# A change to a kernel

A Trainium2 kernel in raw Bass. Each change is traced through the code before it is run; then its result is given, and at the end why.

## The inputs

From the reference program:

~~~python
kernel_name = 'mk_recurrent_d1_jaxref_r8_0b3c7f'
~~~

The reference program's inputs, by name, type and shape:

~~~text
L0_attn_hidden_states: float32 [2, 1024, 512]
L0_attn_Wq: float32 [4096, 512]
L0_attn_Wk: float32 [1024, 512]
L0_attn_Wv: float32 [1024, 512]
L0_attn_Wo: float32 [512, 4096]
L0_attn_Wg: float32 [4096, 512]
L0_attn_Win: float32 [32, 512]
L0_attn_dt_bias: float32 [32]
L0_attn_A_log_bias: float32 [32]
L0_attn_gnorm_w: float32 [128]
L0_ffn_gate: float32 [8, 16]
L0_ffn_kernel: float32 [512, 512]
L0_ffn_bias: float32 [512]
L0_ffn_lora_A: float32 [16, 32, 512]
L0_ffn_lora_B: float32 [16, 512, 32]
L0_ffn_lora_A_shared: float32 [32, 512]
L0_ffn_lora_B_shared: float32 [512, 32]
~~~

## The kernel

This version passes the check below. Parts that the changes do not touch are left out, as marked.

~~~python
from contextlib import ExitStack
import numpy as np
import concourse.bass as bass
from concourse import mybir
from concourse.alu_op_type import AluOpType as ALU
ACT = mybir.ActivationFunctionType
F32 = mybir.dt.float32
F32R = mybir.dt.float32r
P = 128
BATCH, SEQ, HID = 2, 1024, 512
HEADS, GROUPS, D = 32, 8, 128
R = HEADS // GROUPS
KT = HID // P
C = 128
CH = SEQ // C
UNIT = 512
CU = UNIT // C
STEPS = GROUPS * CH
# ... lines 19 to 21 left out
KERN = 4
QGKV, WO = 10, 4
SLABS = QGKV + WO
STREAM = KERN + GROUPS * SLABS
# ... lines 26 to 34 left out
def after(k):
    return k + 2
def fin_done(k):
    return after(k) + CH
def build(nc, x, wstream, kern, win, lora_a, lora_b, shared_a, shared_b, gate, dt_bias, a_log, gnorm,
          bias, cos_t, sin_t, cos_n, sin_n, consts, out):
    ctx = ExitStack()
    with ctx:
        def sb(name, cols, dt=F32, rows=P):
            return ctx.enter_context(nc.sbuf_tensor(name, [rows, cols], dt))
        def sem(name):
            return ctx.enter_context(nc.semaphore(name))
        gl_dram = nc.dram_tensor("gate_layer", (BATCH * SEQ, HID), F32, kind="Internal").ap()
# ... lines 48 to 54 left out
        q32 = sb("q32", 2 * R * UNIT)
# ... lines 56 to 63 left out
        ahead = sb("ahead", 2 * CH * R)
# ... lines 65 to 81 left out
        gcb = sb("gcb", 512)
        sg = sb("sg", 512)
        tq = sb("tq", 512)
        tr = sb("tr", 512)
# ... lines 86 to 102 left out
        q_v = q32[:, :].rearrange("p (u h t) -> p u h t", u=2, h=R)
# ... lines 104 to 106 left out
        def chunk_of(v, s):
            return v[:, s // CU, :, (s % CU) * C:(s % CU + 1) * C]
        def heads(t):
            return t.rearrange("p (h t) -> p h t", h=R)
        ahead_v = ahead[:, :].rearrange("p (k c h) -> p k c h", k=2, c=CH)
        scal_v = scal[:, :].rearrange("p (k c h) -> p k c h", k=2, c=CH)
        NEG, W = range(2)
        DT, CD = range(2)
        neg_all, w_all, dt_all, cd_all = [scal_all[:, i * 256:(i + 1) * 256] for i in range(4)]
        xt = [acc[:, i * 512:(i + 1) * 512] for i in range(CH)]
        xn = [gb[:, i * 512:(i + 1) * 512] for i in range(2)]
        la = s32[:, 0:NT * 512].rearrange("p (t i) -> p t i", t=NT)
        lb = q32[:, 0:NT * 512].rearrange("p (t o) -> p t o", t=NT)
        mix = eg[:, :].rearrange("p (t m) -> p t m", t=NT)
        win32 = k32[:, :]
        bsh = gcb[RANK:2 * RANK, :]
        biasB = st32[:, :]
        ash = kv32[:, 0:P].rearrange("p (k r) -> p k r", k=KT)
        gateP = kv32[:, P:P + NT * LB].rearrange("p (t b) -> p t b", t=NT)
        delta = kv32[:, P + 16:P + 48]
        dtbB = kv32[:, P + 48:P + 80]
        expA = kv32[:, P + 80:P + 112]
        dtT = [q32[0:HEADS, 2048 + i * 512:2560 + i * 512] for i in range(2)]
        soft = [q32[:, 3072 + i * 256:3328 + i * 256] for i in range(3)]
        stats = small[:, 0:12].rearrange("p (i c) -> p i c", i=2)
        mv = small[:, 12:16].rearrange("p (i c) -> p i c", i=2)
        rstd = small[:, 16:18]
        eps_ln = small[:, 20:21]
        eps_rms = small[:, 21:22]
        SK, SA, SB, SX = QGKV, 8, 4, 2
        cst_in = sem("cst_in")
        x_in = [sem(f"x_in{i}") for i in range(CH)]
        lora_in = sem("lora_in")
        small_in = sem("small_in")
        raw_in = [sem(f"raw_in{i}") for i in range(RING)]
        gb_in = [sem(f"gb_in{i}") for i in range(2)]
# ... lines 143 to 148 stand in the diff
                    "oproj_half")
        (pe_s, pe_q, pe_o, pe_y, pe_kv, pe_cs, pe_ss, pe_kt, pe_g, pe_oh) = pe_sems = [
            sem("pe_" + n) for n in pe_names]
        act_names = ("vs_hi", "s_hi", "w_hi", "expg", "decay", "q_hi", "ysq", "ysq_hi", "v32", "v_hi", "kn_hi",
                     "ln_ss", "rms", "kt_hi", "y_hi", "exp_gate", "ln_gate", "sigm")
        (a_vsh, a_sh, a_wh, a_eg, a_dec, a_qh, a_y2, a_y2h, a_v, a_vh, a_knh, a_ln, a_r, a_kth, a_yh,
         a_e, a_u, a_sg) = act_sems = [sem("act_" + n) for n in act_names]
        dve_names = ("scal", "negg", "s_decayed", "vs_lo", "s_lo", "rope", "w_lo", "acc", "krope", "k32",
                     "v_lo", "kn_lo", "state", "kt_lo", "ysq_lo", "ygated", "gclamp")
        (v_scal, v_neg, v_sf, v_vsl, v_sl, v_rope, v_wl, v_acc, v_kr, v_k, v_vl, v_knl, v_st,
         v_ktl, v_y2l, v_yg, v_gc) = dve_sems = [sem("dve_" + n) for n in dve_names]
        pool_names = ("mask", "qsum", "q_lo", "q_decayed", "gated_rms", "y_lo", "silu")
        (g_mask, g_q, g_ql, g_qe, g_t, g_yl, g_silu) = pool_sems = [sem("pool_" + n) for n in pool_names]
        ln_stat, ln_mv, ln_lnv, ln_rstd, ln_xn, ln_tr, ln_xh, ln_xl = [
            sem("ln_" + n) for n in ("stat", "mv", "lnv", "rstd", "xn", "tr", "xh", "xl")]
        p0 = {n: sem("p0_" + n) for n in (
            "win_hi", "win_lo", "shared_hi", "ash_lo", "shared_lo", "mix", "logits", "logits_sb", "logits_t", "a_eff", "b_eff", "ab_hi", "ab_lo",
            "z", "abs", "u", "w", "ln_w", "d", "rd", "lr", "lru", "tiny", "soft", "dt", "exp_a", "g",
            "cum", "cum_sb", "neg_cum", "last", "rows_sb", "chunk_decay", "rest", "exp_rest", "w_state")}
        ax_pe, ax_hi, ax_lo, gl_pe, gl_z, gl_c, gl_e, gl_u, gl_s, gl_g = [
            sem("gl_" + n) for n in ("ax", "ax_hi", "ax_lo", "pe", "z", "clamp", "exp", "ln", "sigm", "gated")]
        fin_m, fin_a, fin_early = sem("fin_mul"), sem("fin_add"), sem("fin_add_early")
        block = ctx.enter_context(nc.Block())
        def early_tiles(s):
            return {5: [0], 6: [1, 2], 7: [3]}.get(s, [])
        o_late = [(QGKV + h, h) for h in (2, 3)]
        def replaced(s, last):
            if s == 0:
                return [(QGKV + h, h) for h in (0, 1)]
            if 2 <= s < CH - 1 and not last:
                return [(2 * (s - 2) + i, WO + 2 * (s - 2) + i) for i in range(2)]
            return []
        def prologue_order():
            return list(enumerate(first_slabs))
# ... lines 183 to 189 stand in the diff
        k_cum = gb[:, 768:1024]
        rest = gb[:, 0:256]
        def a_cat(w):
            return w[:, SA * 512:(SA + 2) * 512].rearrange("p (m r) -> p m r", r=2 * RANK)
        def a_shared(w):
            return a_cat(w)[:, :, RANK:2 * RANK].rearrange("p (k q) r -> p k q r", q=LB)
        def b_shared(w):
            return w[RANK:2 * RANK, SB * 512:(SB + LB) * 512].rearrange("p (q o) -> p q o", q=LB)
        ash_all = ash.unsqueeze(2).to_broadcast([P, KT, LB, RANK])
        bsh_all = bsh.unsqueeze(1).to_broadcast([RANK, LB, HID])
        p0_const = sem("p0_const")
        ones_done = sem("ones_done")
        passed = sem("passed")
        def x_hi(f, act, b, i):
            act.wait_ge(ln_tr, after(b * CH + i))
            f(xh_v[:, :, i * C:(i + 1) * C], [pS, pY][i % 2][:, :].rearrange("p (k t) -> p k t", k=KT), ACT.Copy
              ).then_inc(ln_xh, 1)
        def credit(eng, sems):
            for s_ in sems:
                eng.sem_inc(s_, 1)
        @block.sync
        def _(sp):
            for dst, src in ((cst[:, :], consts[:, 0:4 * P]), (cosT[:, :], cos_t), (sinT[:, :], sin_t),
                             (cosN[:, :], cos_n), (sinN[:, :], sin_n), (gnc[:, :], gnorm)):
                sp.dma_start(dst, src).then_inc(cst_in, 16)
            def tile_back(b, tiles):
                for i in tiles:
                    rows = bass.ds((b * CH + i) * P, P)
                    sp.dma_start(q32[:, i * 512:(i + 1) * 512], gl_dram[rows, :]).then_inc(fin_in[i], 16)
                    sp.dma_start(s32[:, i * 512:(i + 1) * 512], x[rows, :]).then_inc(fin_in[i], 16)
            def decay_rows(c, T, row):
                if c > 0:
                    sp.wait_ge(a_eg, after(T + c - 2))
                    sp.wait_ge(g_mask, after(T + c - 2))
                sp.dma_start(gb[:, (c % 2) * 512:(c % 2 + 1) * 512],
                             cum_rows[bass.ds(row, 1), :].to_broadcast([P, R * C])).then_inc(gb_in[c % 2], 16)
            def slab_load(n, slot, back, src):
                if back:
                    sp.wait_ge(v_wl, after(n - back))
                sp.dma_start(raw[:, slot * 512:(slot + 1) * 512], src).then_inc(raw_in[slot], 16)
            def steps(b, g, last):
                T = b * STEPS + g * CH
                N = b * STREAM + KERN + g * SLABS + QGKV
                row = b * (CH * GROUPS) + g
                for s in range(CH):
                    ms = [m for _, m in (replaced(0, last) + o_late if s == 0 else []) + replaced(s + 1, last)]
                    if s > 0:
                        decay_rows(s + 1, T, row + (s + 1) * GROUPS if s < CH - 1 else row + 1
                                   ) if not (last and s == CH - 1) else None
                    for m in ms:
                        slab_load(N + m, SLOT[m], BACK[m], wstream[bass.ds((g * SLABS + QGKV + m) * P, P), :])
                    if s == 0:
                        decay_rows(1, T, row + GROUPS)
            with sp.Fori(0, BATCH) as b:
                def x_tile(i):
                    sp.wait_ge(fin_m, fin_done(b * CH + i - CH))
# ... lines 246 to 253 stand in the diff
                        (fin_early, after(b * CU - 1)),
                        (out_safe[0], after(b - 1))):
                    sp.wait_ge(s_, value)
                    sp.sem_inc(passed, 1)
                for dst, src in (
                        (bsh, shared_b), (ash, shared_a.rearrange("p (k r) -> p k r", k=KT)),
                        (gateP, gate[bass.ds(b * P, P), :].rearrange("p (t b) -> p t b", t=NT)),
                        (delta, consts[:, 4 * P:4 * P + RANK]),
                        (win32, win), (biasB, bias.to_broadcast([P, HID])),
                        (dtbB, dt_bias.to_broadcast([P, HEADS])),
                        (expA, a_log.to_broadcast([P, HEADS]))):
# ... lines 265 to 277 stand in the diff
                order = prologue_order()
                first_load(order[0:4])
                gate_layer_out(range(CH - 2))
                first_load(order[4:8])
                sp.wait_ge(p0["rows_sb"], b + 1)
                for k in range(2):
                    sp.dma_start(cum_dram[bass.ds((b * 2 + k) * P, P), :], eg[:, k * P:(k + 1) * P]
                                 ).then_inc(cum_out, 16)
                gate_layer_out(range(CH - 2, CH))
                sp.wait_ge(cum_out, (b + 1) * 32)
                sp.sem_inc(passed, 1)
                sp.wait_ge(p0["w_state"], b + 1)
                decay_rows(0, b * STEPS, b * (CH * GROUPS))
                first_load(order[8:10])
                steps(b, 0, False)
                with sp.Fori(1, GROUPS - 1) as g:
# ... lines 294 to 300 stand in the diff
                    sp.wait_ge(pe_y, done)
                    sp.sem_inc(passed, 1)
                    sp.wait_ge(g_t, done)
                    sp.sem_inc(passed, 1)
                    tile_back(b, range(half * CU, (half + 1) * CU))
            for s_ in out_safe:
                sp.wait_ge(s_, after(BATCH - 1))
        @block.tensor
        def _(pe):
            credit(pe, pe_sems + [ln_tr, ax_pe, gl_pe])
            def mm(o, l, r, start, stop):
                return nc.tensor.matmul(o, l, r, start=start, stop=stop)
            def mm3(o, lh_, ll_, rh_, rl_, start, stop):
                mm(o, lh_, rh_, start, False)
                mm(o, lh_, rl_, False, False)
                return mm(o, ll_, rh_, False, stop)
            def scores(t):
                pe.wait_ge(a_qh, after(t)); pe.wait_ge(g_ql, after(t))
                pe.wait_ge(a_kth, after(t)); pe.wait_ge(v_ktl, after(t))
                pe.wait_ge(v_sf, after(t - 1))
                mm3(pS[:, :], kth[:, :], ktl[:, :], qh[:, :], ql[:, :], True, True).then_inc(pe_s, 1)
            def project(bank, k, usb, h_sem, task):
                for kt in range(KT):
                    cols = slice(k * 512 + kt * P, k * 512 + (kt + 1) * P)
                    tok = slice(usb * UNIT, (usb + 1) * UNIT)
                    last = mm3(bank[:, :], wh[:, cols], wl[:, cols], xh_v[:, kt, tok], xl_v[:, kt, tok],
                               kt == 0, kt == KT - 1)
                last.then_inc(h_sem, 1)
            def queries(p, h, usb, n):
                if n is not None:
                    pe.wait_ge(v_wl, after(n))
                pe.wait_ge(v_rope, after(p - 1))
                project(pQ, 2 * h, usb, pe_q, p)
            def gates(p, h, usb, n):
                if n is not None:
# ... lines 336 to 386 left out
            def steps(b, g, first, last):
                T = b * STEPS + g * CH
                N = b * STREAM + KERN + g * SLABS + QGKV
                for s in range(CH):
                    t = T + s
                    ahead = not (last and s >= CU)
                    usb = 1 if s < CU else 0
                    if not (first and s == 0):
                        scores(t)
                    if ahead:
                        queries(t + CU, s % CU, usb, None if s < CU else N + WO + 2 * (s - CU))
# ... lines 398 to 408 left out
                    if ahead:
                        gates(t + CU, s % CU, usb, None if s < CU else N + WO + 2 * (s - CU) + 1)
                if last:
                    output(T + CH - 1, None)
            with pe.Fori(0, BATCH) as b:
# ... lines 414 to 424 left out
                def logits(half):
                    if half == 0:
                        pe.wait_ge(p0["win_lo"], b + 1)
                    pe.wait_ge(ln_xl, after(b * CH + half * CU + CU - 1))
# ... lines 429 to 434 left out
                def lora_matrices():
                    pe.wait_ge(lora_in, (b + 1) * 32)
                    pe.wait_ge(p0["mix"], b + 1)
                    for kt in range(KT):
                        for t in range(NT):
                            last = mm(pQ[:, kt * P:(kt + 1) * P], la[:, t, kt * P:(kt + 1) * P], mix[:, t, :],
                                      t == 0, t == NT - 1)
                    last.then_inc(p0["a_eff"], 1)
                    for t in range(NT):
                        last = mm(pG[:, :], mix[:, t, :], lb[:, t, :], t == 0, t == NT - 1)
                    last.then_inc(p0["b_eff"], 1)
                def lora_rows(q):
                    if q == 0:
                        pe.wait_ge(p0["ab_hi"], b + 1); pe.wait_ge(p0["ab_lo"], b + 1)
                        pe.wait_ge(p0["shared_lo"], b + 1)
                    pe.wait_ge(ln_xl, after(b * CH + 2 * q + 1))
                    bank = [pC, pZ][q % 2]
                    if q >= 2:
                        pe.wait_ge(ax_lo, after(b * LB + q - 2))
                    for kt in range(KT):
                        cols = slice(SA * 512 + (kt * LB + q) * 64, SA * 512 + (kt * LB + q + 1) * 64)
                        tok = slice(q * 256, (q + 1) * 256)
                        last = mm3(bank[0:64, 0:256], wh[:, cols], wl[:, cols], xh_v[:, kt, tok],
                                   xl_v[:, kt, tok], kt == 0, kt == KT - 1)
                    last.then_inc(ax_pe, 1)
                def gate_layer(i):
                    gate_layer_kernel(i)
                    gate_layer_lora(i)
                def gate_layer_kernel(i):
                    n = b * CH + i
                    if i == 0:
                        pe.wait_ge(v_wl, after(b * STREAM + KERN - 1))
                    if i >= 2:
                        pe.wait_ge(gl_z, after(n - 2))
                    tok = slice(i * C, (i + 1) * C)
                    bank = gl_bank[i % 2]
                    for kt in range(KT):
                        w = slice((SK + kt) * 512, (SK + kt + 1) * 512)
                        mm3(bank[:, :], xh_v[:, kt, tok], xl_v[:, kt, tok], wh[:, w], wl[:, w], kt == 0, False)
                def gate_layer_lora(i):
                    bank = gl_bank[i % 2]
                    pe.wait_ge(ax_lo, after(b * LB + i // 2))
                    a = slice(SX * 512 + i * C, SX * 512 + (i + 1) * C)
                    w = slice((SB + i // 2) * 512, (SB + i // 2 + 1) * 512)
                    mm3(bank[:, :], wh[0:64, a], wl[0:64, a], wh[0:64, w], wl[0:64, w], False, True
                        ).then_inc(gl_pe, 1)
                x_transpose(0)
# ... lines 482 to 489 stand in the diff
                lora_rows(0)
                gate_layer_lora(0)
                gate_layer_lora(1)
                logits(0)
                x_transpose(6)
                lora_rows(1)
                gate_layer(2)
                gate_layer(3)
                x_transpose(7)
                lora_rows(2)
                gate_layer(4)
                logits(1)
                gate_layer(5)
                pe.wait_ge(p0["logits_sb"], b + 1)
                pe.sem_inc(passed, 1)
                for c in range(CH):
                    last = nc.tensor.transpose(pQ[:, c * HEADS:(c + 1) * HEADS],
                                               dtT[c // CU][:, (c % CU) * C:(c % CU + 1) * C],
                                               ident[0:HEADS, 0:HEADS])
                last.then_inc(p0["logits_t"], 1)
                lora_rows(3)
                gate_layer(6)
                gate_layer(7)
                pe.wait_ge(p0["g"], b + 1)
                mm(pC[:, 0:256], tri, gb[:, 512:768], True, True).then_inc(p0["cum"], 1)
                base, P0 = b * STREAM + KERN, b * STEPS
                pe.wait_ge(gl_z, after(b * CH + CH - 2))
                keys_values(P0, 0, base + nth(9))
                pe.wait_ge(p0["cum_sb"], b + 1)
                mm(pY[:, 0:256], sel, k_cum, True, True)
                for k in range(2):
                    last = nc.tensor.transpose(pS[:, k * P:(k + 1) * P], k_cum[:, k * P:(k + 1) * P], ident)
                last.then_inc(p0["last"], 1)
                for h in range(R):
                    queries(P0 + h, h, 0, base + nth(2 * h))
# ... lines 525 to 532 left out
        def _(act):
            credit(act, act_sems + [ln_lnv, ln_rstd, ln_xh, ax_hi, gl_e, gl_u, gl_s])
# ... lines 535 to 560 left out
            def exp_cum(c, par, T):
                act.wait_ge(gb_in[par % 2], 8 * T + 16 * (par // 2 + 1))
# ... lines 563 to 593 left out
                act.wait_ge(pe_s, after(c - 1))
                f(kth[:, :], pK[:, 256:384], ACT.Copy).then_inc(a_kth, 1)
            def rms(t):
                act.wait_ge(pe_ss, after(t))
                f(yw[:, :], pZ[:, :], ACT.Ln, scale=1.0 / D, bias=eps_rms).then_inc(a_ln, 1)
                act.wait_ge(a_ln, after(t))
                f(yw[:, :], yw[:, :], ACT.Exp, scale=-0.5).then_inc(a_r, 1)
            def y_hi(t):
                act.wait_ge(v_yg, after(t))
                act.wait_ge(pe_o, after(t - 1))
                f(yh[:, :], yw[:, :], ACT.Copy).then_inc(a_yh, 1)
            def sigmoid(pre, sig, sems, k, ready, free):
                e_, u_, s_ = sems
                act.wait_ge(ready, after(k))
                if free is not None:
                    act.wait_ge(free[0], after(free[1]))
                f(sig[:, :], pre[:, :], ACT.Exp, scale=-1.0).then_inc(e_, 1)
                act.wait_ge(e_, after(k))
                f(sig[:, :], sig[:, :], ACT.Ln, bias=1.0).then_inc(u_, 1)
                act.wait_ge(u_, after(k))
                f(sig[:, :], sig[:, :], ACT.Exp, scale=-1.0).then_inc(s_, 1)
            def gate_sigmoid(p):
                sigmoid(gcb, sg, (a_e, a_u, a_sg), p, v_gc, (g_silu, p - 1))
            def next_decay(c, par, T, b, g):
                exp_cum(c, par, T)
                if par == CH:
                    act.wait_ge(v_neg, after(b * GROUPS + g + 1))
                decay(c, par % CH)
            def steps(b, g, last):
                T = b * STEPS + g * CH
                N = b * STREAM + KERN + g * SLABS + QGKV
                for s in range(CH):
                    t = T + s
                    new = replaced(s, last)
                    nxt = not (last and s == CH - 1)
# ... lines 629 to 648 stand in the diff
                            act.wait_ge(pe_oh, after(T - 1))
                        elif s == CH - 2:
                            act.wait_ge(pe_kv, after(t + 1))
                        else:
                            act.wait_ge(pe_g, after(t + CU - 2))
                        for k, m in new:
                            w_hi(b, g, N, m, k)
                    rms(t)
                    if nxt:
                        keys_t_hi(t + 1)
                        keys_hi(t + 1)
                        state_values(t + 1, (s + 1) % CH)
                    y_hi(t)
                    if s == 0:
                        act.wait_ge(pe_o, after(T - 1))
                        for k, m in o_late:
                            w_hi(b, g, N, m, k)
            with act.Fori(0, BATCH) as b:
                act.wait_ge(cst_in, 6 * 16)
                act.wait_ge(p0_const, 1)
                base, P0 = b * STREAM + KERN, b * STEPS
                def tile_rstd(i):
                    n = b * CH + i
                    act.wait_ge(ln_mv, after(n))
                    f(rstd[:, i % 2:i % 2 + 1], mv[:, i % 2, 1:2], ACT.Ln, bias=eps_ln).then_inc(ln_lnv, 1)
                    act.wait_ge(ln_lnv, after(n))
                    f(rstd[:, i % 2:i % 2 + 1], rstd[:, i % 2:i % 2 + 1], ACT.Exp, scale=-0.5).then_inc(ln_rstd, 1)
                def tile_sigmoid(i):
                    n = b * CH + i
                    sigmoid(gl_pre[i % 2], gl_sig[i % 2], (gl_e, gl_u, gl_s), n, gl_c,
                            (gl_g, n - 2) if i >= 2 else None)
                def rows_hi(q):
                    act.wait_ge(ax_pe, after(b * LB + q))
                    f(wh[0:64, SX * 512 + q * 256:SX * 512 + (q + 1) * 256], [pC, pZ][q % 2][0:64, 0:256],
                      ACT.Copy).then_inc(ax_hi, 1)
# ... lines 684 to 696 left out
                for k in range(KERN):
                    w_hi_at(b * STREAM + k, k, USES[k] * 16 * b + 16, SK + k)
# ... lines 699 to 726 left out
                act.sem_inc(passed, 1)
# ... lines 728 to 768 left out
                act.wait_ge(g_q, after(P0 + CU - 1))
# ... lines 770 to 776 left out
        def _(dve):
            credit(dve, dve_sems + [ln_stat, ln_mv, ln_xn, ln_xl, ax_lo, gl_z, gl_c, fin_early])
            dve.sem_inc(fin_m, 1 + CH)
            tt = nc.vector.tensor_tensor
            stt = nc.vector.scalar_tensor_tensor
            def minus(o, whole, hi):
                return tt(o, whole, hi.bitcast(F32), ALU.subtract)
            def w_lo(n, slot, k, scale=None):
# ... lines 785 to 788 left out
                else:
                    stt(out=slab(wl, k), in0=src, scalar=scale, in1=slab(wh, k).bitcast(F32),
                        op0=ALU.mult, op1=ALU.subtract).then_inc(v_wl, 1)
            def decayed_scores(t, s):
                dve.wait_ge(pe_s, after(t)); dve.wait_ge(a_dec, after(t))
                for h in range(R):
                    c = slice(h * C, (h + 1) * C)
                    last = stt(out=dec[:, c], in0=pS[:, c], scalar=scal_v[:, DT, s, h:h + 1], in1=dec[:, c],
                               op0=ALU.mult, op1=ALU.mult)
                last.then_inc(v_sf, 1)
            def state_values_lo(t, s):
                dve.wait_ge(a_vsh, after(t))
                for h in range(R):
                    c = slice(h * D, (h + 1) * D)
                    last = stt(out=vsl[:, c], in0=v32, scalar=ahead_v[:, W, s, h:h + 1],
                               in1=vsh[:, c].bitcast(F32), op0=ALU.mult, op1=ALU.subtract)
# ... lines 805 to 808 left out
            def rope(p, usb):
# ... lines 810 to 812 left out
                tt(tq[:, :], pQ[:, :], cosT[:, tok], ALU.mult)
                tt(tr[0:64, :], pQ[64:128, :], sinT[64:128, tok], ALU.mult)
                tt(tr[64:128, :], pQ[0:64, :], sinT[0:64, tok], ALU.mult).then_inc(v_rope, 1)
            def accumulate(t, c, first):
# ... lines 817 to 820 left out
                else:
                    tt(a, pO[:, :], a, ALU.add).then_inc(v_acc, 1)
            def key_rope(c, cc):
                dve.wait_ge(a_v, after(c))
                cs = cosN[:, cc * 64:(cc + 1) * 64].unsqueeze(1).to_broadcast([P, 2, 64])
                tt(ka[:, :].rearrange("p (a d) -> p a d", a=2), kv32[:, 0:P].rearrange("p (a d) -> p a d", a=2),
                   cs, ALU.mult)
                tt(kb[:, 0:64], kv32[:, 64:128], sinN[:, cc * P:cc * P + 64], ALU.mult)
                tt(kb[:, 64:128], kv32[:, 0:64], sinN[:, cc * P + 64:(cc + 1) * P], ALU.mult).then_inc(v_kr, 1)
                dve.wait_ge(v_kr, after(c))
                dve.wait_ge(pe_kt, after(c - 1)); dve.wait_ge(a_knh, after(c - 1))
                tt(k32[:, :], ka[:, :], kb[:, :], ALU.add).then_inc(v_k, 1)
# ... lines 833 to 841 left out
            def state(t, s):
# ... lines 843 to 846 left out
                for h in range(R):
                    c = slice(h * D, (h + 1) * D)
                    last = stt(out=st32[:, c], in0=st32[:, c], scalar=scal_v[:, CD, s, h:h + 1], in1=pC[:, c],
                               op0=ALU.mult, op1=ALU.add)
                last.then_inc(v_st, 1)
            def gated(t):
                dve.wait_ge(g_t, after(t))
                tt(yw[:, :], pY[:, :], yw[:, :], ALU.mult).then_inc(v_yg, 1)
# ... lines 855 to 858 left out
            def scalars(dst, first, b, g, done):
                nc.vector.tensor_copy(
                    dst[:, :].rearrange("p (m h) -> p m h", h=R),
                    scal_all[:, first * 256:(first + 2) * 256].rearrange("p (m h) -> p m h", h=HEADS)
                    [:, :, bass.ds(g * R, R)]).then_inc(done, 1)
                dve.wait_ge(done, after(b * GROUPS + g))
            def product(b, i):
                dve.wait_ge(v_acc, after((b + 1) * STEPS - CH + i))
                dve.wait_ge(fin_in[i], (b + 1) * 32)
                q = q32[:, i * 512:(i + 1) * 512]
                tt(q, acc[:, i * 512:(i + 1) * 512], q, ALU.mult).then_inc(fin_m, 1)
            def steps(b, g, first, last):
                T = b * STEPS + g * CH
                N = b * STREAM + KERN + g * SLABS + QGKV
                for s in range(CH):
                    t = T + s
# ... lines 875 to 878 left out
                    nxt = not (last and s == CH - 1)
# ... lines 880 to 882 left out
                    if s == CH - 1 and not last:
                        dve.wait_ge(a_dec, after(t)); dve.wait_ge(v_vsl, after(t))
                        scalars(ahead, 0, b, g + 1, v_neg)
# ... lines 886 to 888 left out
                    if not (last and s >= CU):
                        rope(t + CU, 1 if s < CU else 0)
                    if nxt:
# ... lines 892 to 894 left out
                    if nxt:
# ... lines 896 to 901 left out
                    if last:
                        for i in early_tiles(s):
                            product(b, i)
                            dve.wait_ge(fin_m, fin_done(b * CH + i))
                            q = q32[:, i * 512:(i + 1) * 512]
                            tt(q, q, s32[:, i * 512:(i + 1) * 512], ALU.add).then_inc(fin_early, 1)
                    if nxt:
# ... lines 909 to 911 left out
                    if not (last and s >= CU):
                        gate_clamp(t + CU)
            nc.vector.memset(eps_ln, LN_EPS)
            nc.vector.memset(eps_rms, RMS_EPS).then_inc(p0_const, 1)
            with dve.Fori(0, BATCH) as b:
                dve.wait_ge(cst_in, 6 * 16)
                def statistics(i):
# ... lines 919 to 924 left out
                    dve.sem_inc(passed, 1)
# ... lines 926 to 931 left out
                def normalise(i):
# ... lines 933 to 937 left out
                    nc.vector.tensor_scalar(xn[i % 2], xt[i], mv[:, i % 2, 0:1], rstd[:, i % 2:i % 2 + 1],
                                            ALU.subtract, ALU.mult).then_inc(ln_xn, 1)
# ... lines 940 to 943 left out
                def pre_silu(i):
                    n = b * CH + i
                    dve.wait_ge(gl_pe, after(n))
                    if i >= 2:
                        dve.wait_ge(gl_g, after(n - 2))
                    tt(gl_pre[i % 2][:, :], gl_bank[i % 2][:, :], biasB, ALU.add).then_inc(gl_z, 1)
                    dve.wait_ge(gl_z, after(n))
                    nc.vector.tensor_scalar(gl_pre[i % 2][:, :], gl_pre[i % 2][:, :], G_MIN, None, ALU.max
# ... lines 952 to 964 left out
                for t in range(NT):
                    last = tt(mix[:, t, :].rearrange("p (b r) -> p b r", r=RANK),
                              gateP[:, t, :].unsqueeze(2).to_broadcast([P, LB, RANK]),
                              delta.unsqueeze(1).to_broadcast([P, LB, RANK]), ALU.mult)
# ... lines 969 to 972 left out
                for k in range(KERN):
                    w_lo(b * STREAM + k, k, SK + k)
# ... lines 975 to 1002 left out
                base, P0 = b * STREAM + KERN, b * STEPS
# ... lines 1004 to 1011 left out
                tt(z.rearrange("p (c h) -> p c h", c=CH), pQ[:, 0:256].rearrange("p (c h) -> p c h", c=CH),
# ... lines 1013 to 1018 left out
                dve.wait_ge(p0["w"], b + 1)
                nc.vector.tensor_scalar(d, w1, -1.0, 2.0 ** -25, ALU.add, ALU.max).then_inc(p0["d"], 1)
                stt(out=m, in0=w1, scalar=1.0, in1=u, op0=ALU.is_equal, op1=ALU.mult).then_inc(p0["tiny"], 1)
                dve.wait_ge(p0["d"], b + 1)
                nc.vector.reciprocal(d, d).then_inc(p0["rd"], 1)
                dve.wait_ge(p0["rd"], b + 1); dve.wait_ge(p0["ln_w"], b + 1)
                tt(d, d, lnw, ALU.mult).then_inc(p0["lr"], 1)
                dve.wait_ge(p0["lr"], b + 1)
                tt(d, d, u, ALU.mult).then_inc(p0["lru"], 1)
                dve.wait_ge(p0["lru"], b + 1); dve.wait_ge(p0["tiny"], b + 1)
                tt(d, d, m, ALU.add).then_inc(p0["soft"], 1)
                dve.wait_ge(p0["soft"], b + 1)
                dt = dt_all
                stt(out=dt, in0=z, scalar=0.0, in1=d, op0=ALU.max, op1=ALU.add).then_inc(p0["dt"], 1)
                dve.wait_ge(p0["dt"], b + 1); dve.wait_ge(p0["exp_a"], b + 1)
                stt(out=gb[:, 512:768].rearrange("p (c h) -> p c h", c=CH),
                    in0=dt.rearrange("p (c h) -> p c h", c=CH), scalar=-1.0,
                    in1=expA.unsqueeze(1).to_broadcast([P, CH, HEADS]), op0=ALU.mult, op1=ALU.mult
                    ).then_inc(p0["g"], 1)
                pre_silu(6)
                pre_silu(7)
                dve.wait_ge(p0["cum_sb"], b + 1)
                nc.vector.tensor_scalar(neg_all, k_cum, -1.0, None, ALU.mult
                                        ).then_inc(p0["neg_cum"], 1)
                for m_, k in order[4:6]:
                    w_lo(base + m_, m_ % RING, k)
                dve.wait_ge(p0["last"], b + 1); dve.wait_ge(p0["chunk_decay"], b + 1)
                tt(rest, pY[:, 0:256], k_cum, ALU.subtract).then_inc(p0["rest"], 1)
                key_rope(P0, 0)
                values_lo(P0)
                dve.wait_ge(p0["exp_rest"], b + 1)
                tt(w_all, rest, dt, ALU.mult).then_inc(p0["w_state"], 1)
                dve.wait_ge(p0["neg_cum"], b + 1); dve.wait_ge(p0["w_state"], b + 1)
                dve.wait_ge(p0["chunk_decay"], b + 1)
                dve.wait_ge(a_dec, after(P0 - 1)); dve.wait_ge(v_vsl, after(P0 - 1))
# ... lines 1054 to 1060 stand in the diff
                    w_lo(base + m_, m_ % RING, k)
                keys_t_lo(P0)
                rope(P0 + 1, 0)
                gate_clamp(P0 + 1)
                for m_, k in order[8:10]:
                    w_lo(base + m_, m_ % RING, k)
                rope(P0 + 2, 0)
                gate_clamp(P0 + 2)
                rope(P0 + 3, 0)
                gate_clamp(P0 + 3)
                steps(b, 0, True, False)
                with dve.Fori(1, GROUPS - 1) as g:
                    steps(b, g, False, False)
                steps(b, GROUPS - 1, False, True)
                for i in range(CU, CH):
                    if i == CH - 1:
                        accumulate(b * STEPS + STEPS - 1, i, False)
                    product(b, i)
        @block.gpsimd
        def _(pool):
            credit(pool, pool_sems + [gl_g, fin_a] + out_safe)
            tt = nc.gpsimd.tensor_tensor
            def mask(c, par, T):
                pool.wait_ge(gb_in[par % 2], 8 * T + 16 * (par // 2 + 1))
                pool.wait_ge(a_sh, after(c - 1)); pool.wait_ge(v_sl, after(c - 1))
                pool.sem_inc(passed, 1)
                nc.gpsimd.affine_select(
                    out=dec[:, :], in_=gb[:, (par % 2) * 512:(par % 2 + 1) * 512], compare_op=ALU.is_ge,
                    fill=FILL, base=0, pattern=[[0, R], [1, C]], channel_multiplier=-1).then_inc(g_mask, 1)
            def q_sum(p, par, h):
                pool.wait_ge(v_rope, after(p))
                tt(q_v[:, par, h, :], tq[:, :], tr[:, :], ALU.add).then_inc(g_q, 1)
            def q_lo(c, s):
                pool.wait_ge(a_qh, after(c))
                pool.wait_ge(pe_s, after(c - 1))
                tt(heads(ql[:, :]), chunk_of(q_v, s), heads(qh[:, :]).bitcast(F32), ALU.subtract
                   ).then_inc(g_ql, 1)
            def q_decayed(c, s):
                pool.wait_ge(a_eg, after(c)); pool.wait_ge(g_ql, after(c))
                q = chunk_of(q_v, s)
                tt(q, q, heads(eg[:, :]), ALU.mult).then_inc(g_qe, 1)
            def gated_rms(t, s):
                pool.wait_ge(a_r, after(t))
                tt(heads(yw[:, :]), heads(yw[:, :]), chunk_of(s_v, s), ALU.mult).then_inc(g_t, 1)
            def y_lo(t):
                pool.wait_ge(a_yh, after(t))
                pool.wait_ge(v_yg, after(t)); pool.wait_ge(pe_o, after(t - 1))
                tt(yl[:, :], yw[:, :], yh[:, :].bitcast(F32), ALU.subtract).then_inc(g_yl, 1)
            def silu(p, par, h):
                pool.wait_ge(a_sg, after(p))
                tt(s_v[:, par, h, :], gcb[:, :], sg[:, :], ALU.mult).then_inc(g_silu, 1)
            def store(b, i):
                pool.dma_start(out[bass.ds((b * CH + i) * P, P), :], q32[:, i * 512:(i + 1) * 512]
                               ).then_inc(out_out[i // CU], 16)
            def out_in_dram(b, half):
                pool.wait_ge(out_out[half], (b + 1) * (CU * 16))
                pool.sem_inc(out_safe[half], 1)
            def steps(b, g, last):
                T = b * STEPS + g * CH
                for s in range(CH):
                    t = T + s
# ... lines 1122 to 1128 stand in the diff
                    if not (last and s > CU):
                        silu(t + CU - 1, 1 if 0 < s <= CU else 0, (s - 1) % CU)
                    if ahead:
# ... lines 1132 to 1138 stand in the diff
                        pool.wait_ge(g_silu, after(t + CU - 1))
                    gated_rms(t, s)
                    y_lo(t)
                    if last:
                        for i in early_tiles(s):
                            pool.wait_ge(fin_early, after(b * CU + i))
                            store(b, i)
            with pool.Fori(0, BATCH) as b:
                pool.wait_ge(p0["shared_hi"], b + 1)
                tt(a_shared(wl), ash_all, a_shared(wh).bitcast(F32), ALU.subtract).then_inc(p0["ash_lo"], 1)
                pool.wait_ge(p0["ash_lo"], b + 1)
                tt(b_shared(wl), bsh_all, b_shared(wh).bitcast(F32), ALU.subtract
                   ).then_inc(p0["shared_lo"], 1)
                for i in range(CH):
# ... lines 1153 to 1161 stand in the diff
                for s_ in out_safe:
                    pool.wait_ge(s_, after(b - 1))
                    pool.sem_inc(passed, 1)
                for h in range(R):
                    q_sum(P0 + h, 0, h)
                    if h == R - 1:
                        q_lo(P0, 0)
# ... lines 1169 to 1174 stand in the diff
                steps(b, GROUPS - 1, True)
                out_in_dram(b, 0)
                for i in range(CU, CH):
                    pool.wait_ge(fin_m, fin_done(b * CH + i))
                    q = q32[:, i * 512:(i + 1) * 512]
                    tt(q, q, s32[:, i * 512:(i + 1) * 512], ALU.add).then_inc(fin_a, 1)
                    pool.wait_ge(fin_a, after(b * CU + i - CU))
                    store(b, i)
                out_in_dram(b, 1)
def kernel(**inputs):
    import concourse.bacc as bacc
    from concourse.bass_utils import run_bass_kernel_spmd as run
    f32 = np.float32
    a = {k.replace("L0_attn_", "").replace("L0_ffn_", "f_"): np.asarray(v) for k, v in inputs.items()}
    def by_head(w):
        return w.reshape(-1, R if w.shape[0] == HEADS * D else 1, D, KT, P).transpose(0, 1, 4, 3, 2)
    wq, wg = by_head(a["Wq"]), by_head(a["Wg"])
    wk, wv = by_head(a["Wk"])[:, 0], by_head(a["Wv"])[:, 0]
    kv = np.stack([wk, wv], axis=3).reshape(GROUPS, P, 2, 512).transpose(0, 2, 1, 3)
    qg = np.stack([wq, wg], axis=2).reshape(GROUPS, 2 * R, P, 512)
    wo = a["Wo"].T.reshape(GROUPS, R, P, HID)
    stream = np.concatenate([qg, kv, wo], axis=1).reshape(GROUPS * SLABS * P, 512)
    inv = (1.0 / np.power(f32(10000.0), np.arange(0, D, 2, dtype=f32) / f32(D))).astype(f32)
    ang = np.arange(SEQ, dtype=f32)[:, None] * inv
    cos, sin = np.cos(ang.astype(np.float64)).astype(f32), np.sin(ang.astype(np.float64)).astype(f32)
    cos_t = np.concatenate([cos, cos], axis=1).T
    sin_t = np.concatenate([sin, -sin], axis=1).T
    cos_n = cos.reshape(CH, C, 64).transpose(1, 0, 2).reshape(C, CH * 64)
    sin_n = np.concatenate([-sin, sin], axis=1).reshape(CH, C, P).transpose(1, 0, 2).reshape(C, CH * P)
    i = np.arange(P)
    consts = np.concatenate([np.eye(P), i[:, None] <= i[None, :], np.repeat((i == P - 1)[:, None], P, 1),
                             np.ones((P, P)), (i % RANK)[:, None] == np.arange(RANK)], axis=1).astype(f32)
    arrays = {
        "x": a["hidden_states"].reshape(BATCH * SEQ, HID),
        "wstream": stream,
        "kern": a["f_kernel"],
# ... lines 1211 to 1214 left out
        "shared_b": a["f_lora_B_shared"].T,
# ... lines 1216 to 1232 left out
~~~

## The check

Each version is built for the chip and then run in the instruction-level simulator with its race detector on. The run must end, and the outputs must be finite and agree with the reference within bounds. A version can fail by a data race, a semaphore race, a deadlock, NaN or inf, wrong values, a read of memory that it has not written, or a refusal by the build. The simulator fills memory that was never written with NaN and refuses most reads of bytes that still belong to an earlier tile.

## Change 1, to the kernel above

~~~diff
--- before.py
+++ after.py
@@ -143,6 +143,7 @@
         fin_in = [sem(f"fin_in{i}") for i in range(CH)]
         cum_out = sem("cum_out")
         gl_out = [sem(f"gl_out{i}") for i in range(2)]
+        gl_late = sem("gl_late")
         out_out = [sem(f"out_out{i}") for i in range(2)]
         out_safe = [sem(f"out_safe{i}") for i in range(2)]
         pe_names = ("scores", "qproj", "oproj", "y", "kvproj", "cstate", "sumsq", "ktrans", "gproj",
@@ -183,7 +184,8 @@
         first_slabs = [0, 1, 8, 9, 2, 3, 4, 5, 6, 7]
         def nth(k):
             return first_slabs.index(k)
-        gl_res = [tq, tr]
+        gl_res = [[tq, tr][i % 2][:, :] for i in range(CH - 2)] + [q32[:, 3072:3584], q32[:, 3584:4096]]
+        GL_OUT = (CH - 2) // 2 * 16
         gl_pre = [gcb, dec]
         gl_sig = [sg, yw]
         gl_bank = [pK, pO]
@@ -246,8 +248,6 @@
                     sp.dma_start(xt[i], x[bass.ds((b * CH + i) * P, P), :]).then_inc(x_in[i], 16)
                 for i in range(4):
                     x_tile(i)
-                for k in range(KERN):
-                    slab_load(b * STREAM + k, k, 0, kern[k * P:(k + 1) * P, :])
                 for s_, value in (
                         (v_st, after(b * STEPS - 1)), (pe_cs, after(b * STEPS - 1)),
                         (pe_s, after(b * STEPS - 1)),
@@ -265,13 +265,15 @@
                     sp.dma_start(dst, src).then_inc(small_in, 16)
                 sp.dma_start(la, lora_a.rearrange("(t p) i -> p t i", p=P)).then_inc(lora_in, 16)
                 sp.dma_start(lb, lora_b.rearrange("(t p) o -> p t o", p=P)).then_inc(lora_in, 16)
+                for k in range(KERN):
+                    slab_load(b * STREAM + k, k, 0, kern[k * P:(k + 1) * P, :])
                 for i in range(4, CH):
                     x_tile(i)
                 def gate_layer_out(tiles):
                     for i in tiles:
                         sp.wait_ge(gl_g, after(b * CH + i))
-                        sp.dma_start(gl_dram[bass.ds((b * CH + i) * P, P), :], gl_res[i % 2][:, :]
-                                     ).then_inc(gl_out[i % 2], 16)
+                        sp.dma_start(gl_dram[bass.ds((b * CH + i) * P, P), :], gl_res[i]
+                                     ).then_inc(gl_out[i % 2] if i < CH - 2 else gl_late, 16)
                 def first_load(pairs):
                     for m, k in pairs:
                         slab_load(b * STREAM + KERN + m, m % RING, RING, wstream[k * P:(k + 1) * P, :])
@@ -294,7 +296,9 @@
                     steps(b, g, False)
                 steps(b, GROUPS - 1, True)
                 for s_ in gl_out:
-                    sp.wait_ge(s_, (b + 1) * (CH // 2 * 16))
+                    sp.wait_ge(s_, (b + 1) * GL_OUT)
+                    sp.sem_inc(passed, 1)
+                sp.wait_ge(gl_late, (b + 1) * 32)
                 sp.sem_inc(passed, 1)
                 for half in range(2):
                     done = after(b * STEPS + STEPS - 1 - (1 - half) * CU)
@@ -482,8 +486,8 @@
                 x_transpose(1)
                 x_transpose(2)
                 x_transpose(3)
+                lora_matrices()
                 gate_layer_kernel(0)
-                lora_matrices()
                 gate_layer_kernel(1)
                 x_transpose(4)
                 x_transpose(5)
@@ -629,20 +633,18 @@
                     scores_hi(t)
                     if not (last and s > CU):
                         gate_sigmoid(t + CU - 1)
-                    if nxt and last and s >= CU:
+                    if nxt and last and s > CU:
                         q_hi(t + 1, (s + 1) % CH)
-                    if nxt and s > 0:
+                    if nxt:
                         next_decay(t + 1, s + 1, T, b, g)
                     if nxt:
                         values(t + 1)
                     y_square(t)
                     if nxt:
                         values_hi(t + 1)
-                        if s == 0:
-                            next_decay(t + 1, s + 1, T, b, g)
                         if s % CU == CU - 1:
                             act.wait_ge(g_q, after(t + CU))
-                        if not (last and s >= CU):
+                        if not (last and s > CU):
                             q_hi(t + 1, (s + 1) % CH)
                     if new:
                         if s == 0:
@@ -1054,7 +1056,7 @@
                 scalars(ahead, 0, b, 0, v_neg)
                 keys_lo(P0)
                 for s_ in gl_out:
-                    dve.wait_ge(s_, (b + 1) * (CH // 2 * 16))
+                    dve.wait_ge(s_, (b + 1) * GL_OUT)
                 rope(P0, 0)
                 gate_clamp(P0)
                 for m_, k in order[6:8]:
@@ -1122,7 +1124,7 @@
                     ahead = not (last and s >= CU)
                     par = 1 if s < CU else 0
                     nxt = not (last and s == CH - 1)
-                    if nxt and not ahead:
+                    if nxt and last and s > CU:
                         q_lo(t + 1, (s + 1) % CH)
                     if nxt:
                         mask(t + 1, s + 1, T)
@@ -1132,7 +1134,7 @@
                         pool.wait_ge(pe_y, after(t - 1))
                         q_sum(t + CU, par, s % CU)
                     if nxt:
-                        if ahead:
+                        if not (last and s > CU):
                             q_lo(t + 1, (s + 1) % CH)
                         q_decayed(t + 1, (s + 1) % CH)
                     if s % CU == 0:
@@ -1153,9 +1155,9 @@
                     n = b * CH + i
                     pool.wait_ge(gl_s, after(n))
                     pool.wait_ge(gl_c, after(n))
-                    if i >= 2:
-                        pool.wait_ge(gl_out[i % 2], b * (CH // 2 * 16) + i // 2 * 16)
-                    tt(gl_res[i % 2][:, :], gl_pre[i % 2][:, :], gl_sig[i % 2][:, :], ALU.mult).then_inc(gl_g, 1)
+                    if 2 <= i < CH - 2:
+                        pool.wait_ge(gl_out[i % 2], b * GL_OUT + i // 2 * 16)
+                    tt(gl_res[i], gl_pre[i % 2][:, :], gl_sig[i % 2][:, :], ALU.mult).then_inc(gl_g, 1)
                 P0 = b * STEPS
                 pool.wait_ge(gl_s, after(b * CH + CH - 1))
                 mask(P0, 0, P0)
@@ -1169,6 +1171,8 @@
                         q_decayed(P0, 0)
                     else:
                         silu(P0 + h, 0, h)
+                pool.wait_ge(gl_late, (b + 1) * 32)
+                pool.sem_inc(passed, 1)
                 steps(b, 0, False)
                 with pool.Fori(1, GROUPS - 1) as g:
                     steps(b, g, False)
~~~

### Trace

1. Hunks in order.
 - New semaphore `gl_late`.
 - `gl_res` becomes eight APs: tiles 0..5 in `tq`/`tr`, tile 6 in `q32[:, 3072:3584]`, tile 7 in `q32[:, 3584:4096]`. `GL_OUT` = 6//2*16 = 48.
 - SP: the `kern` slab loads (raw slots 0..3, `raw_in`) move behind the small and lora loads.
 - `gate_layer_out`: tiles 6 and 7 count on `gl_late`.
 - SP tail: waits 48 per batch on `gl_out` and 32 per batch on `gl_late`.
 - PE: `lora_matrices()` (`pQ`, `pG`) moves before `gate_layer_kernel(0)` (`pK`).
 - ACT: the s == 0 `next_decay` moves before `values`; in the last group at s == 4, `q_hi` moves late.
 - DVE: the wait before `rope(P0, 0)` becomes 48.
 - Pool: `q_lo` at last, s == 4 moves late; the gate product uses the new buffers; a `gl_late` wait precedes `steps(b, 0, False)`.

2. Semaphore arithmetic. Parity 0 of `gl_out` gets tiles 0, 2, 4 and parity 1 gets 1, 3, 5, so 3*16 = 48 each. Pool waits `b * GL_OUT + i // 2 * 16`: at b = 0, i = 2 and 3 need 16, i = 4 and 5 need 32. At b = 1 these are 64 and 80. DMA 2 is issued only after `gl_g` of tile 2, whose producer already waited for 16, so two DMAs of one parity are never in flight together. `gl_late` may have both DMAs in flight, and the Trainium skill's DMA page warns that partial counts then say nothing. Every wait on it asks for the full `(b + 1) * 32`, which both must complete to reach.

3. Extent of the new buffers. `q32` has 2*4*512 = 4096 columns, so 3584:4096 is its last block. All fp32, SBUF, 128 partitions, and `nc.gpsimd.tensor_tensor` sees only SBUF operands. Legal.

4. Does tile 6 overwrite live softplus scratch? `soft` covers 3072:3840, which overlaps both new blocks. Pool waits `gl_c` for n = 6, raised by `pre_silu(6)`. DVE reaches that call only after `dve.wait_ge(p0["dt"], b + 1)`. `dt` came after waits on `soft`, `lru`, `tiny`, `ln_w` and `w`, so the DVE and ACT uses in that chain have finished. The later instructions `g`, `neg_all`, `rest` and `w_all` use `gb`, `scal_all`, `kv32` and `pY`. `dtT` ends at column 3072. No overlap is live.

5. Previous batch on those columns: output tiles 6 and 7 are stored from `q32` 3072:4096. Pool itself runs `out_in_dram(b, 1)`, waiting `out_out[1]` for all four stores, before the next trip. The `tile_back` loads were consumed by `product`, and Pool waited on `fin_m`. Ordered.

6. Next writer of those columns: `q_sum(t + CU, par, s % CU)` with par = 1, at s = 2 and s = 3 of group 0. The prologue's `q_sum(P0 + h, 0, h)` writes only 0:2048. Pool's `gl_late` wait stands before `steps(b, 0, False)`, so both DMA reads are over. Can that wait hang? SP issues tiles 6 and 7 after `gl_g` for them, and Pool produces those before `mask(P0, 0, P0)`; SP's preceding `rows_sb` wait concerns the cum chain, whose printed links do not pass through Pool's new wait. It cannot block on itself.

7. `tq` and `tr`: last gate DMAs are tiles 4 and 5; DVE waits 48*(b+1) on both before `rope(P0, 0)` writes them. The old tiles 6 and 7 no longer live there. SP's reads of `gl_dram` in `tile_back` follow the `gl_out` and `gl_late` waits.

8. Moved `kern` loads. `slab_load(..., 0, ...)` carries no wait, so raw reuse leans on `x_tile`'s `fin_m` waits. These still come first, plus the waits on `v_st` to `out_safe[0]`, so the guard is stronger. All of those waits concern batch b-1; none needs a slab of batch b. Order of increments per `raw_in` slot stays kern first, then `first_load`.

9. PE move. `lora_matrices` waits `lora_in` and `p0["mix"]`. DVE computes `mix` ahead of the `w_lo` calls for KERN, and `gate_layer_kernel(0)` needs those `w_lo` results, so the new PE order follows DVE's. The wait it now runs ahead of is `v_wl` of KERN-1. Did that protect `pQ` or `pG`? Their printed batch-end reader is DVE (`rope`; `gate_clamp`'s body is left out), and `mix` follows those reads on DVE. `normalise` at 4 and 5 would need transposes no later than 3 by its two-buffer `xn`; transpose 4 stood behind `lora_matrices` before as well. The lines between are left out.

10. ACT at s == 0: can the early `next_decay(T+1, 1)` close a cycle? It waits `gb_in[1]`, issued by SP after slab loads m = 0..3. Those wait `v_wl` of earlier slabs; the `SLOT` and `BACK` tables are left out. The prologue's `m % RING` with back `RING`, over four kern slots, suggests a ring of 4, giving slabs from steps 5 and 6 of the previous group, or `order[6:10]` in group 0. DVE handles the latter before `rope(P0 + 2, 0)`, without ACT's step-0 `values`. The `w_hi` calls of step 0 stood behind `next_decay` already, so they add no new edge.

11. The remaining edges of that move: `mask(T+1)` waits `a_sh(T)`, produced by `scores_hi(T)` earlier on ACT, and `v_sl(T)` from DVE. `decay_rows(1)` waits `a_eg` and `g_mask` of T-1, both past. The items jumped over are `values(T+1)`, `y_square(T)`, `values_hi(T+1)`. The order now equals that used at every s > 0. `eg` and `dec` guards sit in `exp_cum` and `decay`, partly left out, but they travel with the calls.

12. Last group, s == 4: ACT runs `next_decay`, `values`, `y_square`, `values_hi`, then `q_hi(t+1, 5)`. Pool runs `mask`, `silu`, then `q_lo`, `q_decayed`. The two guards are complementary on both engines: `s > CU` early, `not (last and s > CU)` late, so exactly one call per step, and counts of `a_qh` and `g_ql` are unchanged. Query data for chunk 5 was awaited at s == 3 through `g_q`. `q_lo` waits `a_qh(t+1)`, and ACT's predecessors need `mask(t+1)`, already ahead on Pool. `gated_rms(t)` follows `q_decayed(t+1)`, and ACT's `rms(t)` follows `q_hi`; no loop forms.

13. At last, s = 5 and 6 keep the old early order. Pool's `silu` at s = 4 writes `s_v[:, 1, 3]`, columns 3584:4096 of `s32`, clear of the half-0 `tile_back`.

14. Weighing. The riskiest new access is Pool's write of tiles 6 and 7 into `q32` over `soft`, closed by the `p0["dt"]` wait before `pre_silu(6)`, with the later reuse closed by Pool's `gl_late` wait. The residual doubt is the early `next_decay` at s == 0 against unseen slot tables. The forecast is that the check passes.

Verdict before the run: it passes the check (chance of passing: 86 in 100).

### Result

The version failed with a data race.

~~~text
RaceCondition: Single-core race (core 0)
WRITE(gcb) without proper synchronization with prior op READ(gcb) which is Pool instruction #14, but this WRITE is only synchronized with Pool instructions through #13.
Prior Instruction I-7296 :  PL TensorTensor wait:S[gl_clamp]>=R[Pool_tmp_7292] out=[dt.float32@q32_set+3072:[[4096, 128], [1, 512]]] in=[dt.float32@gcb_set:[[512, 128], [1, 512]], dt.float32@sg_set:[[512, 128], [1, 512]]] op=AluOpType.mult  update:S[gl_gated]++1
Current Instruction I-5703 : DVE TensorScalarPtr wait:S[pool_silu]>=R[DVE_tmp_5673] out=[dt.float32@gcb_set:[[512, 128], [1, 512]]] in=[dt.float32@pG_set:[[512, 128], [1, 512]], -43] op0=AluOpType.max reverse0=False op1=AluOpType.bypass reverse1=False apply_transpose=False is_tensor_scalar_addr=False is_scalar_tensor_tensor=False is_tensor_tensor_scan=False negate_second_output=False  update:S[dve_gclamp]++1
~~~

## Trying a fix

The message sets DVE's `gate_clamp(P0)` write of `gcb` against Pool instruction #14, the tile 6 product, which reads `gcb` and `sg` and writes `q32` from column 3072; DVE is synchronized with Pool only through #13, tile 5. `pre_silu(7)` waits `gl_g` for tile 5 only. Before the change, the `gl_out` waits before `rope(P0, 0)` covered the DMAs of tiles 6 and 7, each issued after its `gl_g`, so they also ordered these Pool reads. The line `dve.wait_ge(s_, (b + 1) * GL_OUT)` now ends at tiles 4 and 5, and `g_silu` at P0 - 1 adds nothing. A repair must give DVE the products' completion, not their DMAs. Waiting for tile 7 there also covers its reads of `dec` and `yw`, and `v_gc` passes the order to ACT's `sg` write.

~~~diff
--- before.py
+++ after.py
@@ -1058,4 +1058,5 @@
                 for s_ in gl_out:
                     dve.wait_ge(s_, (b + 1) * GL_OUT)
+                dve.wait_ge(gl_g, after(b * CH + CH - 1))
                 rope(P0, 0)
                 gate_clamp(P0)
~~~

`gl_g` starts with one credit and gains one per tile, so `after(b * CH + CH - 1)` is reached exactly when the tile 7 product ends, and tile 6 precedes it on Pool. The old DMA waits at this place already implied that product, so no new cycle should arise. The late DMAs stay off DVE's path. The remaining risk is a second fault in batch 1 or in the moved `next_decay`, `lora_matrices` or `q_hi`, whose guards are partly left out. Chance of passing: 84 in 100.

The patched version passed the check.

The run confirms the added `gl_g` edge; the patched version was not run on a chip. The patch cures the fault but adds more order than needed: `rope(P0, 0)` writes `tq` and `tr`, yet now waits for both late products, and `gcb` needs only tile 6. "A repair must give DVE the products' completion, not their DMAs" is too strong: a wait on the full `gl_late` count would imply both products too, as the old `gl_out` waits did. No run tested the tile 7 part alone. "`g_silu` at P0 - 1" rests on the left-out `gate_clamp` body: the message gives `pool_silu` but no value.

## Why change 1 failed

A buffer that an engine overwrites must first be released by its last reader, whichever signal carries that. Here the 64 count on `gl_out` did so indirectly, and 48 no longer does. A chip is exposed too: engines synchronise only through semaphores, as the Trainium skill's architecture overview states, and no printed wait orders this pair. Whether DVE would actually overtake Pool is not run.

The trace in hindsight. Step 7 went wrong. It met the lowered DVE wait and checked it only for `tq` and `tr`: "DVE waits 48*(b+1) on both before `rope(P0, 0)` writes them". It assumed the old wait guarded nothing but the DMA sources. The next call, `gate_clamp(P0)`, was never visited, nor were the inputs of the product, `gl_pre = [gcb, dec]` and `gl_sig = [sg, yw]`.

The wait `dve.wait_ge(gl_g, after(n - 2))` in the printed `pre_silu` and the buffer that `gate_sigmoid` pairs with `v_gc` were enough to expose the missing edge.

Step 14 then named the new destination in `q32` as the riskiest access, although the danger lay in the unchanged source of that same instruction. The column ranges in steps 3, 4 and 6 and the counts in step 2 recount correctly.

To carry over. When a change moves some DMAs off a semaphore and lowers a wait on it, list everything the old threshold implied, including that the producer of each DMA's data had finished reading its own inputs. Then check every later write on the waiting engine against that list, not only writes to the DMA's source.
